# A change to a kernel

A Trainium2 kernel in Tile. Each change is traced through the code before it is run; then its result is given, and at the end why.

## The inputs

From the reference program:

~~~python
kernel_name = 'mk_conv_preact_d2_conv_nchw128_261b6a'
~~~

The reference program's inputs, by name, type and shape:

~~~text
x: float32 [8, 128, 128, 128]
L0_conv_temp_f: float32 [8, 1, 1]
L0_conv_w1: float32 [8, 128, 1, 1]
L0_conv_b1: float32 [8]
L0_conv_bn_gamma: float32 [8]
L0_conv_bn_beta: float32 [8]
L0_conv_bn_mean: float32 [8]
L0_conv_bn_var: float32 [8]
L0_conv_w2: float32 [128, 8, 1, 1]
L0_conv_b2: float32 [128]
L0_conv_projf_w: float32 [128, 256, 1, 1]
L0_conv_temp_s: float32 [8, 1, 1]
L0_conv_q1_w: float32 [128, 128, 1, 1]
L0_conv_q1_b: float32 [128]
L0_conv_k1_w: float32 [128, 128, 1, 1]
L0_conv_k1_b: float32 [128]
L0_conv_v1_w: float32 [128, 128, 1, 1]
L0_conv_v1_b: float32 [128]
L0_conv_q3_w: float32 [64, 2, 3, 3]
L0_conv_q5_w: float32 [64, 2, 5, 5]
L0_conv_k3_w: float32 [64, 2, 3, 3]
L0_conv_k5_w: float32 [64, 2, 5, 5]
L0_conv_v3_w: float32 [64, 2, 3, 3]
L0_conv_v5_w: float32 [64, 2, 5, 5]
L0_conv_c3_w: float32 [64, 2, 3, 3]
L0_conv_c5_w: float32 [64, 2, 5, 5]
L0_conv_projs_w: float32 [128, 256, 1, 1]
L1_conv_W_in: float32 [128, 512]
L1_conv_conv_w: float32 [256, 4]
L1_conv_conv_b: float32 [256]
L1_conv_W_xproj: float32 [256, 40]
L1_conv_W_dt: float32 [8, 256]
L1_conv_b_dt: float32 [256]
L1_conv_A_log: float32 [256, 16]
L1_conv_D_param: float32 [256]
L1_conv_W_out: float32 [256, 128]
~~~

## The kernel

This version passes the check below. Parts that the changes do not touch are left out, as marked.

~~~python
from contextlib import ExitStack
import numpy as np
import concourse.bass as bass
import concourse.tile as tile
from concourse import mybir
from concourse._compat import with_exitstack
F32 = mybir.dt.float32
AF = mybir.ActivationFunctionType
ALU = mybir.AluOpType
AX = mybir.AxisListType
PSUM = bass.MemoryType.PSUM
DRAM = bass.MemoryType.DRAM
B, C, H, W = 8, 128, 128, 128
HW = H * W
NH, HD = 8, 16
NG = C // 2
NK = C // 16
NU = 65
DI, DS, DR = 256, 16, 8
NORM_EPS = 1e-5
L2_EPS = 1e-12
GR = 33
PL = GR * GR
T = 512
_CONSTS = [
# ... lines 26 to 57 left out
    sel = np.zeros((128, 2, 4, 128))
# ... lines 59 to 69 left out
_WPACK = ["q", "k", "v", "pf1", "pf2", "ps1", "ps2"]
def _layout(a):
# ... lines 72 to 99 left out
    wx = np.zeros((128, 2, 128), np.float32)
# ... lines 101 to 104 left out
    o["gath"] = np.tile(np.eye(32, dtype=np.float32), (4, 1))
# ... lines 106 to 110 left out
class InOrder:
    def __init__(self, tc, engine):
        self.tc, self.engine, self.last = tc, engine, None
    def __getattr__(self, name):
        method = getattr(self.engine, name)
        def call(*args, **kwargs):
            made = method(*args, **kwargs)
            if self.last is not None:
                after = mybir.DependencyInfo(mybir.DependencyClass.NoSync, mybir.DependencyReason.DATA)
                self.tc.add_manual_dep(made.ins, self.last, after, reason="in order")
            self.last = made.ins.name
            return made
        return call
@with_exitstack
def tile_kernel(ctx: ExitStack, tc: tile.TileContext, I: dict, out: bass.AP):
    nc = tc.nc
    dram = ctx.enter_context(tc.tile_pool(name="dram", bufs=1, space=DRAM))
    last = ctx.enter_context(tc.tile_pool(name="last", bufs=1))
    layer0 = ctx.enter_context(ExitStack())
    keep = layer0.enter_context(tc.tile_pool(name="keep", bufs=1))
    def scratch(name, shape):
        return dram.tile(shape, F32, name=name)
    XN = scratch("XN", [B, C, HW])
    XR = scratch("XR", [B, C, HW])
    PQKVX = [scratch(f"P{n}", [B, C, 16, PL]) for n in "qkvx"]
    R1 = scratch("R1", [B, NK, HW])
    OFL = scratch("OFL", [B, C, HW])
    VS = scratch("VS", [B, NG, 128, 256])
    LS = scratch("LS", [B, NG, 128, 256])
    X1 = scratch("X1", [B, C, HW])
    cst = keep.tile([128, len(_CONSTS) * 128], F32, name="cst")
    nc.sync.dma_start(cst, I["consts"])
    def const(name, n=1):
        i = _CONSTS.index(name)
        return cst[:, i * 128 : (i + n) * 128]
    eye = const("ident")
    wp = keep.tile([128, len(_WPACK) * 128 + NK], F32, name="wp")
    nc.scalar.dma_start(wp, I["wpack"])
    def weight(name):
        i = _WPACK.index(name)
        return wp[:, i * 128 : (i + 1) * 128]
    w1T = wp[:, len(_WPACK) * 128 :]
    cvec = keep.tile([128, 5], F32, name="cvec")
    nc.scalar.dma_start(cvec, I["cvec"])
    eps = keep.tile([128, 1], F32, name="eps")
    nc.vector.memset(eps, NORM_EPS)
    rF = keep.tile([128, B], F32, name="rF")
    aS = keep.tile([128, B, HD], F32, name="aS")
    aF = keep.tile([128, B, 256], F32, name="aF")
    gn1 = last.tile([128, B, 2], F32, name="gn1")
    def group_norm(pool, psum, stats, scale, shift):
        mv = pool.tile([128, 2], F32, name="gn_mv")
        nc.vector.bn_aggr(mv, stats)
        gm = psum.tile([128, 512], F32, name="gn_gm", tag="ps")
        nc.tensor.matmul(gm[:, 0:1], lhsT=const("group4"), rhs=mv[:, 0:1], start=True, stop=True)
        d = pool.tile([128, 2], F32, name="gn_d")
        nc.vector.tensor_copy(d[:, 0:1], gm[:, 0:1])
        v = pool.tile([128, 1], F32, name="gn_v")
        nc.vector.tensor_tensor(d[:, 1:2], mv[:, 0:1], d[:, 0:1], ALU.subtract)
        nc.vector.scalar_tensor_tensor(v, d[:, 1:2], d[:, 1:2], mv[:, 1:2], ALU.mult, ALU.add)
        gv = psum.tile([128, 512], F32, name="gn_gv", tag="ps")
        nc.tensor.matmul(gv[:, 0:1], lhsT=const("group4"), rhs=v, start=True, stop=True)
        sd = pool.tile([128, 1], F32, name="gn_sd")
# ... lines 174 to 177 left out
    def attention(pool, psum, gram, r_row, r_col, temp):
        s = pool.tile([128, 128], F32, name="at_s")
        nc.vector.tensor_scalar(s, gram, r_row, None, ALU.mult)
        tp = psum.tile([128, 512], F32, name="at_t", tag="ps")
        nc.tensor.transpose(tp[:, :128], s, eye)
        a = pool.tile([128, 128], F32, name="at_a")
# ... lines 184 to 186 left out
        mx = pool.tile([128, 1], F32, name="at_m")
        nc.vector.tensor_reduce(mx, a, AX.X, ALU.max, negate=True)
        sm = pool.tile([128, 1], F32, name="at_sum")
        e = pool.tile([128, 128], F32, name="at_e")
        nc.scalar.activation(e, a, AF.Exp, bias=mx, accum_out=sm)
# ... lines 192 to 194 left out
    with tc.tile_pool(name="a_x", bufs=4) as xp_, tc.tile_pool(name="a_p", bufs=5) as pp_, tc.tile_pool(
        name="a_t", bufs=2
    ) as tp_, tc.tile_pool(name="a_s", bufs=2) as sp_, tc.tile_pool(name="a_ps", bufs=8, space=PSUM) as psum:
        XQ = HW // 4
        planes = {}
        for b in range(B):
            xts = [xp_.tile([128, XQ], F32, name="xt") for _ in range(4)]
            st = sp_.tile([128, 32, 6], F32, name="st")
# ... lines 203 to 206 left out
            ss = sp_.tile([128, 2], F32, name="ss")
            mv = group_norm(sp_, psum, st.rearrange("p a b -> p (a b)"), ss[:, 0:1], ss[:, 1:2])
            m = sp_.tile([128, 2], F32, name="m")
# ... lines 210 to 217 left out
            def group(R):
                q = min(R, 31) // 8
                if R == 8 * q:
                    nr = 9 if q == 3 else 8
                    for n in "qkvx":
                        t = planes[n] = pp_.tile([128, 4, 4, 9, GR], F32, name=f"p{n}", tag="planes")
# ... lines 224 to 238 left out
                for n in range(3):
                    ps = psum.tile([128, 4, W], F32, name="a_mm", tag="ps")
# ... lines 241 to 263 left out
            for i in range(HW // px):
# ... lines 265 to 277 left out
                r1 = tp_.tile([NK, px], F32, name="r1")
                for j in range(px // 512):
                    ps = psum.tile([128, 512], F32, name="a_mr", tag="ps")
# ... lines 281 to 286 left out
    with tc.tile_pool(name="b_x", bufs=1) as xp_, tc.tile_pool(name="b_g", bufs=1) as gp_, tc.tile_pool(
        name="b_w", bufs=3
    ) as wk, tc.tile_pool(name="b_s", bufs=2) as sp_, tc.tile_pool(name="b_ps", bufs=8, space=PSUM) as psum:
        xh = xp_.tile([128, C, W], F32, name="xh")
        w2 = gp_.tile([13 * (NK + 1), 13 * C], F32, name="w2")
        nc.sync.dma_start(w2, I["w2blk"])
        bn = gp_.tile([128, 5, NK], F32, name="bn")
        nc.sync.dma_start(bn.rearrange("p a k -> p (a k)"), I["bn"].partition_broadcast(128))
        bs = gp_.tile([128, 2, NK], F32, name="bs")
# ... lines 296 to 301 left out
        R = gp_.tile([128, NU, NK + 1], F32, name="R")
        nc.vector.memset(R, 1.0)
        tcm, cm, sm, sneg = const("tc"), const("cm"), const("sm"), const("sneg")
        for b in range(B):
# ... lines 306 to 308 left out
            r1h = sp_.tile([128, NK, W], F32, name="r1h")
            nc.scalar.dma_start(r1h, R1[b].rearrange("k (h w) -> h k w", w=W))
            for q in range(2):
                yp = psum.tile([128, 4, 128], F32, name="r_y", tag="ps")
                for k in range(4):
                    nc.tensor.matmul(yp[:, k, :], lhsT=r1h[:, 4 * q + k, :], rhs=tcm, start=True, stop=True)
                ys = wk.tile([128, 4, 128], F32, name="ys")
                nc.scalar.copy(ys, yp)
                rp = psum.tile([128, 512], F32, name="r_x", tag="ps")
# ... lines 318 to 326 left out
            G = gp_.tile([128, NU, C], F32, name="G")
            Gf = G.rearrange("p s c -> p (s c)")
            n13 = 13 * (NK + 1)
            for u in range(5):
                tp = psum.tile([128, 512], F32, name="r_t", tag="ps")
                nc.tensor.transpose(tp[:n13, :128], R[:, u * 13 : (u + 1) * 13, :].rearrange("p s k -> p (s k)"), eye)
                rt = wk.tile([n13, 128], F32, name="rt")
                nc.vector.tensor_copy(rt, tp[:n13, :128])
                for c0 in range(0, 13 * C, 512):
                    n = min(512, 13 * C - c0)
                    gp = psum.tile([128, 512], F32, name="r_g", tag="ps")
                    nc.tensor.matmul(gp[:, :n], lhsT=rt, rhs=w2[:, c0 : c0 + n], start=True, stop=True)
                    nc.scalar.activation(Gf[:, u * 13 * C + c0 : u * 13 * C + c0 + n], gp[:, :n], AF.Sigmoid)
            gram = psum.tile([128, 512], F32, name="f_gram", tag="ps")
            for d in (1, 0):
                xr = xp_.tile([128, C, 64], F32, name="xr")
# ... lines 343 to 351 left out
            fp = psum.tile([128, 512], F32, name="f_t", tag="ps")
# ... lines 353 to 356 left out
            def fft_y(g):
                yp = psum.tile([128, 4, 128], F32, name="x_y", tag="ps")
                for c in range(4):
                    nc.tensor.matmul(yp[:, c, :], lhsT=xh[:, 4 * g + c, :], rhs=tcm, start=True, stop=True)
                ys = wk.tile([128, 4, 128], F32, name="ys")
                nc.scalar.copy(ys, yp)
                live["y", g] = ys
            def fft_x(g):
                ys = live.pop(("y", g))
                xs = psum.tile([128, 4, 128], F32, name="x_x", tag="ps")
# ... lines 367 to 371 left out
                pr = wk.tile([128, 4, 128], F32, name="pr")
# ... lines 373 to 378 left out
            def fft_q(g):
                pr = live.pop(("p", g))
                qs = wk.tile([128, 2, 4, 128], F32, name="qs")
                for i in range(2):
                    qp = psum.tile([128, 2, 2, 128], F32, name="x_q", tag="ps")
# ... lines 384 to 394 left out
            def fft_o(g):
                qs = live.pop(("q", g))
                op = psum.tile([128, 4, 128], F32, name="x_o", tag="ps")
                nc.tensor.matmul(op, lhsT=const("a1"), rhs=qs[:, 0], start=True, stop=False)
                nc.tensor.matmul(op, lhsT=const("a2"), rhs=qs[:, 1], start=False, stop=True)
                if g % 2 == 0:
                    live["o"] = wk.tile([128, 8, 128], F32, name="ya")
                ya = live["o"]
                nc.scalar.activation(ya[:, 4 * (g % 2) : 4 * (g % 2) + 4, :], op, AF.Abs)
                if g % 2:
                    c0 = 4 * (g - 1)
                    nc.gpsimd.dma_start(OFL[b, c0 : c0 + 8].rearrange("c (h w) -> h c w", w=W), ya)
# ... lines 407 to 410 left out
    with tc.tile_pool(name="c_w", bufs=1) as cw_, tc.tile_pool(name="c_qk", bufs=1) as qkp, tc.tile_pool(
        name="c_x", bufs=3
    ) as srcp, tc.tile_pool(name="c_v", bufs=6) as vp_, tc.tile_pool(name="c_s", bufs=2) as sp_, tc.tile_pool(
        name="c_ps", bufs=6, space=PSUM
    ) as psum, tc.tile_pool(name="c_gr", bufs=1, space=PSUM) as gps_:
        taps = cw_.tile([128, NG // 4, 4, 4, 32], F32, name="taps")
# ... lines 417 to 422 left out
        def conv(b, cv, gq, use):
            src = srcp.tile([128, 2, PL], F32, name="src")
            for f in range(2):
                nc.sync.dma_start(src[:, f, :], PQKVX[cv][b + f, 8 * gq : 8 * gq + 8].rearrange("c n s -> (c n) s"))
            grid = src.rearrange("p f (i j) -> p f i j", j=GR)
            banks = [psum.tile([128, 2, 256], F32, name="c_mm", tag="ps") for _ in range(4)]
            for o in range(4):
                for r in range(4):
                    rs = slice(32 * r, 32 * r + 32)
                    for s in range(4):
                        y0, x0 = 8 * s + o // 2, o % 2
                        nc.tensor.matmul(
                            banks[r][32 * s : 32 * s + 32].rearrange("p f (i j) -> p f i j", j=32),
                            lhsT=taps[rs, gq, cv, o, :], rhs=grid[rs, :, y0 : y0 + 8, x0 : x0 + 32],
                            start=(o == 0), stop=(o == 3),
                        )
            for r in range(4):
                use(cv, 4 * gq + r, banks[r])
        def squares(cv, g, ps):
            for f in range(2):
                junk = sp_.tile([128, 256], F32, name="junk")
                nc.scalar.activation(junk, ps[:, f], AF.Square, accum_out=sq[:, f, cv, g : g + 1])
        def use_q(cv, g, ps):
            squares(cv, g, ps)
            nc.vector.tensor_scalar(qm[:, 0, g % HD], ps, ofkind[:, 0:1], None, ALU.mult)
            nc.vector.tensor_scalar(qm[:, 1, g % HD], ps, ofkind[:, 1:2], None, ALU.mult)
        def use_k(cv, g, ps):
            squares(cv, g, ps)
            nc.vector.tensor_copy(kk[:, g % HD], ps)
        def use_v(cv, g, ps):
            o = vp_.tile([128, 2, 256], F32, name="vst")
            if g % 2:
                nc.scalar.copy(o, ps)
            else:
                nc.vector.tensor_copy(o, ps)
            nc.scalar.dma_start((VS if cv == 2 else LS)[b : b + 2, g].rearrange("f p n -> p f n"), o)
        for b in range(0, B, 2):
            sq = sp_.tile([128, 2, 2, NG], F32, name="sq")
            at = gps_.tile([128, 2, 3, HD], F32, name="c_at")
            for blk in range(4):
                qm = qkp.tile([128, 2, HD, 2, 256], F32, name="qm")
                kk = qkp.tile([128, HD, 2, 256], F32, name="kk")
                for gq in range(4 * blk, 4 * blk + 4):
                    for cv, use in ((0, use_q), (2, use_v), (1, use_k)):
                        conv(b, cv, gq, use)
                for f in range(2):
                    gram = gps_.tile([128, HD], F32, name="c_gram")
                    for n in range(256):
                        j = n % 4
                        nc.tensor.matmul(
                            gram[32 * j : 32 * j + 32, :], lhsT=qm[:, :, :, f, n].rearrange("p a g -> p (a g)"),
                            rhs=kk[:, :, f, n], start=(n < 4), stop=(n >= 252),
                        )
                    gs = sp_.tile([128, HD], F32, name="gs")
                    nc.vector.tensor_copy(gs, gram)
                    js, gb = slice(32 * blk, 32 * blk + 32), slice(HD * blk, HD * blk + HD)
                    nc.tensor.matmul(at[js, f, 0], lhsT=sums4, rhs=gs, start=True, stop=True)
                    for n in range(2):
                        nc.tensor.matmul(at[js, f, 1 + n], lhsT=kinds, rhs=sq[:, f, n, gb], start=True, stop=True)
                for gq in range(4 * blk, 4 * blk + 4):
                    conv(b, 3, gq, use_v)
            for f in range(2):
                rn = sp_.tile([128, 2, HD], F32, name="rn")
                nc.scalar.activation(rn, at[:, f, 1:3], AF.Sqrt)
                nc.vector.tensor_scalar(rn, rn, L2_EPS, None, ALU.max)
                nc.vector.reciprocal(rn, rn)
                rq = sp_.tile([128, 1], F32, name="rq")
                nc.vector.tensor_tensor(rn[:, 0], rn[:, 0], same16, ALU.mult)
                nc.vector.tensor_reduce(rq, rn[:, 0], AX.X, ALU.add)
                a = sp_.tile([128, HD], F32, name="at_a")
                nc.vector.tensor_tensor(a, at[:, f, 0], rn[:, 1], ALU.mult)
                nc.vector.tensor_scalar(a, a, rq, cvec[:, 4:5], ALU.mult, ALU.mult)
                mx = sp_.tile([128, 1], F32, name="at_m")
                nc.vector.tensor_reduce(mx, a, AX.X, ALU.max, negate=True)
                sm = sp_.tile([128, 1], F32, name="at_sum")
                nc.scalar.activation(a, a, AF.Exp, bias=mx, accum_out=sm)
                nc.vector.reciprocal(sm, sm)
                nc.vector.tensor_scalar(aS[:, b + f, :], a, sm, None, ALU.mult)
    with tc.tile_pool(name="d_o", bufs=1) as op_, tc.tile_pool(name="d_v", bufs=2) as vp_, tc.tile_pool(
        name="d_k", bufs=3
    ) as kp, tc.tile_pool(
        name="d_w", bufs=3
    ) as wk, tc.tile_pool(name="d_s", bufs=2) as sp_, tc.tile_pool(name="d_ps", bufs=8, space=PSUM) as psum:
        RB = 4
        of = op_.tile([128, W, RB, H // RB], F32, name="of")
        for b in range(B):
            ab = sp_.tile([128, 128], F32, name="ab")
            nc.vector.tensor_tensor(
                ab.rearrange("p (a g) -> p a g", g=HD), const("blocks").rearrange("p (a g) -> p a g", g=HD),
                aS[:, b, :].unsqueeze(1).to_broadcast([128, NH, HD]), ALU.mult,
            )
            mp = psum.tile([128, 512], F32, name="d_m", tag="ps")
            nc.tensor.matmul(mp[:, :128], lhsT=ab, rhs=weight("ps1"), start=True, stop=True)
            mT = sp_.tile([128, 128], F32, name="mT")
            nc.vector.tensor_copy(mT, mp[:, :128])
            st = sp_.tile([128, 32, 6], F32, name="st")
            live = {}
            def mix(i):
                xn = kp.tile([128, RB, W], F32, name="d_xn")
                nc.sync.dma_start(xn.rearrange("p h w -> p (h w)"), XN[b, :, i * RB * W : (i + 1) * RB * W])
                ker = kp.tile([128, RB, 3, 128], F32, name="ker")
                nc.sync.dma_start(ker, I["ker"][:, i * RB : (i + 1) * RB])
                pq = wk.tile([128, RB, 256], F32, name="pq")
                for j in range(0, RB, 2):
                    ps = psum.tile([128, 2, 256], F32, name="d_a", tag="ps")
                    for r in range(2):
                        nc.tensor.matmul(ps[:, r, :], lhsT=xn[:, j + r, :], rhs=aF[:, b, :], start=True, stop=True)
                    nc.vector.tensor_copy(pq[:, j : j + 2, :], ps)
                live[i] = (pq, ker)
            def back(i):
                pq, ker = live.pop(i)
                sq = wk.tile([128, RB, 2, 128], F32, name="sq")
                for j in range(0, RB, 2):
                    ps = psum.tile([128, 2, 256], F32, name="d_b", tag="ps")
                    for r in range(2):
                        kr = ker[:, j + r].rearrange("p t m -> p (t m)")
                        nc.tensor.matmul(ps[:, r, :], lhsT=pq[:, j + r, 0:128], rhs=kr[:, 128:384], start=True, stop=False)
                        nc.tensor.matmul(ps[:, r, :], lhsT=pq[:, j + r, 128:256], rhs=kr[:, 0:256], start=False, stop=True)
                    nc.scalar.activation(sq[:, j : j + 2], ps.rearrange("p r (t m) -> p r t m", t=2), AF.Square)
                nc.gpsimd.tensor_tensor(sq[:, :, 0, :], sq[:, :, 0, :], sq[:, :, 1, :], ALU.add)
                nc.scalar.activation(
                    of[:, :, :, i].rearrange("p m e -> p e m"), sq[:, :, 0, :], AF.Sqrt
# ... lines 545 to 553 left out
            for i in range(HW // 512):
                px = slice(i * 512, (i + 1) * 512)
                ld = {}
                for name, frm in (("of", OFL), ("x", I["x"])):
                    ld[name] = wk.tile([128, 512], F32, name=f"d_{name}")
                    nc.sync.dma_start(ld[name], frm[b, :, px])
                if i % 4 == 0:
                    for name, frm in (("vs", VS), ("ls", LS)):
                        band[name] = vp_.tile([128, 16, 4, 32], F32, name=f"d_{name}")
# ... lines 563 to 570 left out
                ps = psum.tile([128, 512], F32, name="d_p", tag="ps")
                by4 = ps.rearrange("p (n j) -> p n j", j=32)
                nc.tensor.matmul(ps, lhsT=weight("pf2"), rhs=ld["of"], start=True, stop=False)
                nc.tensor.matmul(by4, lhsT=mT, rhs=ld["vs"], start=False, stop=False)
                nc.tensor.matmul(by4, lhsT=weight("ps2"), rhs=ld["ls"], start=False, stop=False)
                nc.tensor.matmul(ps, lhsT=weight("pf1"), rhs=off[:, px], start=False, stop=True)
                x1 = wk.tile([128, 512], F32, name="x1")
                nat = [t.rearrange("p (y j e) -> p y e j", y=4, e=4) for t in (x1, ld["x"])]
                nc.vector.tensor_tensor(nat[0], ps.rearrange("p (y e j) -> p y e j", y=4, e=4), nat[1], ALU.add)
                nc.vector.bn_stats(st[:, i, :], x1)
                nc.gpsimd.dma_start(X1[b, :, px], x1)
            group_norm(sp_, psum, st.rearrange("p a b -> p (a b)"), gn1[:, b, 0:1], gn1[:, b, 1:2])
    layer0.close()
    NCH = HW // T
    NQ, NM, NR, NBK = 4, 4, 32, DI // 32
    QR = 32
    with tc.tile_pool(name="e_c", bufs=1) as cp, tc.tile_pool(name="e_w", bufs=2) as wk, tc.tile_pool(
        name="e_h", bufs=3
    ) as hp, tc.tile_pool(name="e_d", bufs=3, space=DRAM) as dp, tc.tile_pool(
        name="e_y", bufs=1, space=PSUM
    ) as yps, tc.tile_pool(name="e_b", bufs=2, space=PSUM) as bps, tc.tile_pool(
        name="e_a", bufs=1, space=PSUM
    ) as hbp, tc.tile_pool(name="e_g", bufs=2, space=PSUM) as psum:
        sel = cp.tile([128, 2, NM, 128], F32, name="sel")
        nc.sync.dma_start(sel.rearrange("p a n d -> p (a n d)"), I["sel"])
        gath = cp.tile([128, NR], F32, name="gath")
        nc.sync.dma_start(gath, I["gath"])
        win = cp.tile([128, 2 * DI], F32, name="win")
        nc.sync.dma_start(win, I["win"])
        wx = cp.tile([128, 2, 128], F32, name="wx")
        nc.sync.dma_start(wx.rearrange("p a n -> p (a n)"), I["wx"])
        wdt = cp.tile([128, DI], F32, name="wdt")
        nc.sync.dma_start(wdt, I["wdt"])
        wout = cp.tile([128, 2, C], F32, name="wout")
        nc.sync.dma_start(wout.rearrange("p a c -> p (a c)"), I["wout"])
        dv = cp.tile([128, 6], F32, name="dv")
        nc.sync.dma_start(dv, I["dvec"])
        conv_b, b_dt, d_par = dv[:, 0:2], dv[:, 2:4], dv[:, 4:6]
        dg = cp.tile([128, 2, 128], F32, name="dg")
        nc.sync.dma_start(dg[:, 0, :], I["consts"][:, 0:128])
        nc.vector.tensor_scalar(dg[:, 1, :], dg[:, 0, :], d_par[:, 1:2], None, ALU.mult)
        nc.vector.tensor_scalar(dg[:, 0, :], dg[:, 0, :], d_par[:, 0:1], None, ALU.mult)
        A = cp.tile([128, NM, NBK], F32, name="A")
        nc.sync.dma_start(A.rearrange("p m k -> p (m k)"), I["alog"])
        nc.scalar.activation(A, A, AF.Exp)
        nc.vector.tensor_scalar(A, A, -1.0, None, ALU.mult)
        wf = cp.tile([128, 4, DI], F32, name="wf")
        nc.sync.dma_start(wf.rearrange("p a d -> p (a d)"), I["cw"].partition_broadcast(128))
        for k in range(4):
            nc.vector.tensor_tensor(wf[:, k, :], wf[:, k, :], win[:, 0:DI], ALU.mult)
        state = cp.tile([128, NM, NBK], F32, name="state")
        ch = {}
        total = B * NCH
        RT = T // W
        image = {}
        def load(i):
            b, k = divmod(i, NCH)
            xin = wk.tile([128, T], F32, name="xin", bufs=3)
            nc.sync.dma_start(xin, X1[b, :, k * T : (k + 1) * T])
            ch[i] = {"xin": xin}
        def rows_of(b, r0):
            t = wk.tile([128, W, QR], F32, name="acc")
            nc.sync.dma_start(t, X1[b].rearrange("c (w h) -> c w h", h=H)[:, :, r0 : r0 + QR])
            image[b, r0] = t
        pe, dve, act, gps = (InOrder(tc, e) for e in (nc.tensor, nc.vector, nc.scalar, nc.gpsimd))
        def spread(i, j, m):
            ps = (psum if j else bps).tile([128, T], F32, name="e_bc", tag="ps" if j else "bp")
            pe.matmul(ps, lhsT=sel[:, j, m, :], rhs=ch[i]["dbl"], start=True, stop=True)
            ch[i]["bc"[j], m] = ps
        def spread_c(i, m):
            t = wk.tile([128, T], F32, name="crep", bufs=4)
            act.copy(t, ch[i]["c", m])
            ch[i]["c", m] = t
        def repeat(i, what, h):
            t = wk.tile([128, 4, T], F32, name=f"{what}rep", bufs=4)
            d = ch[i][what + "d"][h]
            for q in range(NQ):
                nc.sync.dma_start(t[q * NR : (q + 1) * NR], d.rearrange("(k r) t -> r k t", r=NR))
            ch[i][what, h] = t
        def norm(i):
            b, k = divmod(i, NCH)
            c = ch[i]
            u = c["u"] = wk.tile([128, 3 + T], F32, name="u")
            act.activation(u[:, 3:], c["xin"], AF.Identity, bias=gn1[:, b, 1:2], scale=gn1[:, b, 0:1])
            if k:
                act.copy(u[:, 0:3], ch[i - 1]["u"][:, T : T + 3])
            else:
                gps.memset(u[:, 0:3], 0.0)
            c["xc"] = wk.tile([128, 2, T], F32, name="xc")
            c["sz"] = wk.tile([128, 2, T], F32, name="sz")
            c["dl"] = wk.tile([128, 2, T], F32, name="dl", bufs=1)
            c["du"] = wk.tile([128, 2, T], F32, name="du", bufs=1)
            c["dld"] = dp.tile([2, 128, T], F32, name="dld")
            c["dud"] = dp.tile([2, 128, T], F32, name="dud")
        def conv(i, h):
            c = ch[i]
            ps = c["xcp", h] = psum.tile([128, T], F32, name="e_xc", tag="ps")
            for t in range(4):
                pe.matmul(
                    ps, lhsT=wf[:, t, h * 128 : (h + 1) * 128], rhs=c["u"][:, t : t + T], start=(t == 0), stop=(t == 3)
                )
        def conv_act(i, h):
            c = ch[i]
            act.activation(c["xc"][:, h, :], c.pop(("xcp", h)), AF.Silu, bias=conv_b[:, h : h + 1])
        def gate(i, h):
            c = ch[i]
            ps = psum.tile([128, T], F32, name="e_z", tag="ps")
            pe.matmul(ps, lhsT=win[:, DI + h * 128 : DI + (h + 1) * 128], rhs=c["u"][:, 3:], start=True, stop=True)
            act.activation(c["sz"][:, h, :], ps, AF.Silu)
        def xproj(i):
            c = ch[i]
            ps = c["xp"] = psum.tile([128, T], F32, name="e_x", tag="ps")
            for h in range(2):
                pe.matmul(ps, lhsT=wx[:, h, :], rhs=c["xc"][:, h, :], start=(h == 0), stop=(h == 1))
        def xproj_act(i):
            c = ch[i]
            c["dbl"] = wk.tile([128, T], F32, name="dbl")
            act.copy(c["dbl"], c.pop("xp"))
        def step_size(i, h):
            c = ch[i]
            ps = c["dp", h] = psum.tile([128, T], F32, name="e_dt", tag="ps")
            pe.matmul(ps, lhsT=wdt[:, h * 128 : (h + 1) * 128], rhs=c["dbl"], start=True, stop=True)
        def step_size_act(i, h):
            c = ch[i]
            act.activation(c["dl"][:, h, :], c.pop(("dp", h)), AF.Softplus, bias=b_dt[:, h : h + 1])
        def drive(i):
            c = ch[i]
            gps.tensor_tensor(c["du"], c["dl"], c["xc"], ALU.mult)
            for what in ("dl", "du"):
                nc.sync.dma_start(c[what + "d"].rearrange("h p t -> p h t"), c[what])
                for h in range(2):
                    repeat(i, what, h)
        def gated(i):
            c = ch[i]
            c["yt"] = wk.tile([128, 2, T], F32, name="yt", bufs=1)
            dve.tensor_tensor(c["yt"], c.pop("y"), c["sz"], ALU.mult)
        def project(i):
            c = ch[i]
            ps = c["o"] = psum.tile([128, T], F32, name="e_o", tag="ps")
            for h in range(2):
                pe.matmul(ps, lhsT=wout[:, h, :], rhs=c["yt"][:, h, :], start=(h == 0), stop=(h == 1))
        def residual(i):
            b, k = divmod(i, NCH)
            r = k * RT % QR
            acc = image[b, k * RT - r]
            o = acc[:, :, r : r + RT].rearrange("p w h -> p h w")
            dve.tensor_tensor(o, ch[i].pop("o").rearrange("p (h w) -> p h w", w=W), o, ALU.add)
            if r + RT == QR:
                to = out[b].rearrange("c (w h) -> c w h", h=H)[:, :, k * RT - r : k * RT - r + QR]
                nc.scalar.dma_start(to, image.pop((b, k * RT - r)))
        def skip(i):
            c = ch[i]
            c["y"] = yps.tile([128, 2, T], F32, name="y")
            for h in range(2):
                for j in range(4):
                    js = slice(j * NR, (j + 1) * NR)
                    pe.matmul(
                        c["y"][js, h, :], lhsT=dg[:, h, js], rhs=c["xc"][:, h, :],
                        start=True, stop=False, skip_group_check=True,
                    )
        ST = 16
        def where(n):
            i, s = divmod(n, ST)
            return i, s // 4, s % 4
        dAs, hss, hcs = {}, {}, {}
        def decay(n):
            i, m, g = where(n)
            for j in range(2):
                kk = 2 * g + j
                dA = hp.tile([128, T], F32, name="dA", bufs=6)
                act.activation(dA, ch[i]["dl", g // 2][:, kk % 4, :], AF.Exp, scale=A[:, m, kk : kk + 1])
                dAs[n, j] = dA
        def scan(n):
            i, m, g = where(n)
            hb = hbp.tile([128, 2, T], F32, name="hb")
            du = ch[i]["du", g // 2][:, 2 * (g % 2) : 2 * (g % 2) + 2, :]
            dve.tensor_tensor(hb, ch[i]["b", m].unsqueeze(1).to_broadcast([128, 2, T]), du, ALU.mult)
            hs = hss[n] = hp.tile([128, 2, T], F32, name="hs")
            for j in range(2):
                h0 = state[:, m, 2 * g + j : 2 * g + j + 1] if i % NCH else 0.0
                dve.tensor_tensor_scan(hs[:, j, :], dAs.pop((n, j)), hb[:, j, :], h0, ALU.mult, ALU.add)
            hc = hcs[n] = hp.tile([128, 2, T], F32, name="hc", bufs=5)
            gps.tensor_tensor(hc, hs, ch[i]["c", m].unsqueeze(1).to_broadcast([128, 2, T]), ALU.mult)
        def keep_state(n):
            i, m, g = where(n)
            act.copy(state[:, m, 2 * g : 2 * g + 2], hss.pop(n)[:, :, T - 1])
        def add(n):
            i, m, g = where(n)
            for j in range(4):
                pe.matmul(
                    ch[i]["y"][j * NR : (j + 1) * NR, g // 2, :], lhsT=gath, rhs=hcs[n - 1 + j // 2][:, j % 2, :],
                    start=False, stop=(m == NM - 1), skip_group_check=True,
                )
            del hcs[n - 1], hcs[n]
        def prepare(i):
            return {
                0: [lambda: norm(i)],
                2: [lambda: conv(i, 0)],
                4: [lambda: conv(i, 1)],
                5: [lambda: conv_act(i, 0), lambda: conv_act(i, 1), lambda: gate(i, 0), lambda: gate(i, 1)],
                6: [lambda: xproj(i)],
                7: [lambda: xproj_act(i), lambda: step_size(i, 0), lambda: step_size(i, 1)],
                8: [lambda: step_size_act(i, 0), lambda: step_size_act(i, 1), lambda: drive(i)],
                12: [lambda: spread(i, 0, 0)],
                14: [lambda: spread(i, 1, 0), lambda: spread_c(i, 0)],
            }
        load(0)
        load(1)
        for fs in prepare(0).values():
            for f in fs:
                f()
        decay(0)
        decay(1)
        for n in range(total * ST):
            i, s = divmod(n, ST)
            b, k = divmod(i, NCH)
            if s == 0:
                if i + 2 < total:
                    load(i + 2)
                if k * RT % QR == 0:
                    rows_of(b, k * RT)
                ahead = prepare(i + 1) if i + 1 < total else {}
            if n:
                keep_state(n - 1)
            if n + 2 < total * ST:
                decay(n + 2)
            scan(n)
            if s % 4 == 0 and s < 12:
                spread(i, 0, s // 4 + 1)
            if s % 4 == 2 and s < 12:
                spread(i, 1, s // 4 + 1)
                spread_c(i, s // 4 + 1)
            if n and s % 2 == 0:
                add(n - 1)
            if s == 1:
                if i:
                    gated(i - 1)
                    project(i - 1)
                skip(i)
            if s == 3 and i:
                residual(i - 1)
            for f in ahead.get(s, ()):
                f()
        add(total * ST - 1)
        gated(total - 1)
        project(total - 1)
        residual(total - 1)
def kernel(**inputs):
    import concourse.bacc as bacc
    from concourse.bass_utils import run_bass_kernel_spmd
    nc = bacc.Bacc("TRN2", target_bir_lowering=False, num_devices=1)
    arrays, ins = {}, {}
    for name, a in _layout(inputs).items():
        arrays[f"in_{name}"] = a
        ins[name] = nc.dram_tensor(f"in_{name}", a.shape, mybir.dt.from_np(a.dtype), kind="ExternalInput").ap()
    out = nc.dram_tensor("out_0", (B, C, HW), F32, kind="ExternalOutput").ap()
    with tile.TileContext(nc) as tc:
        tile_kernel(tc, ins, out)
    r = run_bass_kernel_spmd(nc, [arrays], core_ids=[0])
    return r.results[0]["out_0"].reshape(B, C, H, W)
~~~

## The check

Each version is built for the chip and then run in the instruction-level simulator with its race detector on. The run must end, and the outputs must be finite and agree with the reference within bounds. A version can fail by a data race, a semaphore race, a deadlock, NaN or inf, wrong values, a read of memory that it has not written, or a refusal by the build. The simulator fills memory that was never written with NaN and refuses most reads of bytes that still belong to an earlier tile. Tile gives a tile its slot at its first write; tiles of one tag take their slots in the order in which the code first writes them, while other ready work may be reordered; a deadlock over slots is found when the kernel is built.

## Change 1, to the kernel above

~~~diff
--- before.py
+++ after.py
@@ -589,8 +589,8 @@
     ) as hp, tc.tile_pool(name="e_d", bufs=3, space=DRAM) as dp, tc.tile_pool(
         name="e_y", bufs=1, space=PSUM
     ) as yps, tc.tile_pool(name="e_b", bufs=2, space=PSUM) as bps, tc.tile_pool(
-        name="e_a", bufs=1, space=PSUM
-    ) as hbp, tc.tile_pool(name="e_g", bufs=2, space=PSUM) as psum:
+        name="e_a", bufs=2, space=PSUM
+    ) as hbp, tc.tile_pool(name="e_g", bufs=1, space=PSUM) as psum:
         sel = cp.tile([128, 2, NM, 128], F32, name="sel")
         nc.sync.dma_start(sel.rearrange("p a n d -> p (a n d)"), I["sel"])
         gath = cp.tile([128, NR], F32, name="gath")
@@ -625,7 +625,7 @@
         image = {}
         def load(i):
             b, k = divmod(i, NCH)
-            xin = wk.tile([128, T], F32, name="xin", bufs=3)
+            xin = wk.tile([128, T], F32, name="xin", bufs=2)
             nc.sync.dma_start(xin, X1[b, :, k * T : (k + 1) * T])
             ch[i] = {"xin": xin}
         def rows_of(b, r0):
@@ -633,20 +633,14 @@
             nc.sync.dma_start(t, X1[b].rearrange("c (w h) -> c w h", h=H)[:, :, r0 : r0 + QR])
             image[b, r0] = t
         pe, dve, act, gps = (InOrder(tc, e) for e in (nc.tensor, nc.vector, nc.scalar, nc.gpsimd))
-        def spread(i, j, m):
-            ps = (psum if j else bps).tile([128, T], F32, name="e_bc", tag="ps" if j else "bp")
-            pe.matmul(ps, lhsT=sel[:, j, m, :], rhs=ch[i]["dbl"], start=True, stop=True)
-            ch[i]["bc"[j], m] = ps
-        def spread_c(i, m):
-            t = wk.tile([128, T], F32, name="crep", bufs=4)
-            act.copy(t, ch[i]["c", m])
-            ch[i]["c", m] = t
-        def repeat(i, what, h):
-            t = wk.tile([128, 4, T], F32, name=f"{what}rep", bufs=4)
-            d = ch[i][what + "d"][h]
-            for q in range(NQ):
-                nc.sync.dma_start(t[q * NR : (q + 1) * NR], d.rearrange("(k r) t -> r k t", r=NR))
-            ch[i][what, h] = t
+        ST = 16
+        SHARED = (0, 2)
+        def where(n):
+            i, s = divmod(n, ST)
+            h, m, g = s // 8, s // 2 % 4, s % 2
+            return i, h, m, g, g == 1 and m in SHARED
+        def there(i):
+            return 0 <= i < total
         def norm(i):
             b, k = divmod(i, NCH)
             c = ch[i]
@@ -658,163 +652,205 @@
                 gps.memset(u[:, 0:3], 0.0)
             c["xc"] = wk.tile([128, 2, T], F32, name="xc")
             c["sz"] = wk.tile([128, 2, T], F32, name="sz")
-            c["dl"] = wk.tile([128, 2, T], F32, name="dl", bufs=1)
-            c["du"] = wk.tile([128, 2, T], F32, name="du", bufs=1)
-            c["dld"] = dp.tile([2, 128, T], F32, name="dld")
-            c["dud"] = dp.tile([2, 128, T], F32, name="dud")
         def conv(i, h):
             c = ch[i]
-            ps = c["xcp", h] = psum.tile([128, T], F32, name="e_xc", tag="ps")
+            ps = psum.tile([128, T], F32, name="e_xc", tag="ps")
             for t in range(4):
                 pe.matmul(
                     ps, lhsT=wf[:, t, h * 128 : (h + 1) * 128], rhs=c["u"][:, t : t + T], start=(t == 0), stop=(t == 3)
                 )
-        def conv_act(i, h):
-            c = ch[i]
-            act.activation(c["xc"][:, h, :], c.pop(("xcp", h)), AF.Silu, bias=conv_b[:, h : h + 1])
+            act.activation(c["xc"][:, h, :], ps, AF.Identity, bias=conv_b[:, h : h + 1])
         def gate(i, h):
             c = ch[i]
             ps = psum.tile([128, T], F32, name="e_z", tag="ps")
             pe.matmul(ps, lhsT=win[:, DI + h * 128 : DI + (h + 1) * 128], rhs=c["u"][:, 3:], start=True, stop=True)
-            act.activation(c["sz"][:, h, :], ps, AF.Silu)
+            act.copy(c["sz"][:, h, :], ps)
+        def silu(i):
+            for t in ("xc", "sz"):
+                act.activation(ch[i][t], ch[i][t], AF.Silu)
         def xproj(i):
             c = ch[i]
-            ps = c["xp"] = psum.tile([128, T], F32, name="e_x", tag="ps")
+            ps = psum.tile([128, T], F32, name="e_x", tag="ps")
             for h in range(2):
                 pe.matmul(ps, lhsT=wx[:, h, :], rhs=c["xc"][:, h, :], start=(h == 0), stop=(h == 1))
-        def xproj_act(i):
-            c = ch[i]
             c["dbl"] = wk.tile([128, T], F32, name="dbl")
-            act.copy(c["dbl"], c.pop("xp"))
-        def step_size(i, h):
-            c = ch[i]
-            ps = c["dp", h] = psum.tile([128, T], F32, name="e_dt", tag="ps")
-            pe.matmul(ps, lhsT=wdt[:, h * 128 : (h + 1) * 128], rhs=c["dbl"], start=True, stop=True)
-        def step_size_act(i, h):
-            c = ch[i]
-            act.activation(c["dl"][:, h, :], c.pop(("dp", h)), AF.Softplus, bias=b_dt[:, h : h + 1])
+            act.copy(c["dbl"], ps)
+        def step_sizes(i):
+            c = ch[i]
+            c["dl"] = wk.tile([128, 2, T], F32, name="dl", bufs=1)
+            for h in range(2):
+                ps = psum.tile([128, T], F32, name="e_dt", tag="ps")
+                pe.matmul(ps, lhsT=wdt[:, h * 128 : (h + 1) * 128], rhs=c["dbl"], start=True, stop=True)
+                act.activation(c["dl"][:, h, :], ps, AF.Softplus, bias=b_dt[:, h : h + 1])
         def drive(i):
             c = ch[i]
+            c["du"] = wk.tile([128, 2, T], F32, name="du", bufs=1)
             gps.tensor_tensor(c["du"], c["dl"], c["xc"], ALU.mult)
+            d = {}
             for what in ("dl", "du"):
-                nc.sync.dma_start(c[what + "d"].rearrange("h p t -> p h t"), c[what])
-                for h in range(2):
-                    repeat(i, what, h)
+                d[what] = dp.tile([2, 128, T], F32, name=what + "d")
+                nc.sync.dma_start(d[what].rearrange("h p t -> p h t"), c.pop(what))
+            for h in range(2):
+                for what in ("dl", "du"):
+                    t = wk.tile([128, 4, T], F32, name=f"{what}rep", bufs=3)
+                    for q in range(NQ):
+                        nc.sync.dma_start(t[q * NR : (q + 1) * NR], d[what][h].rearrange("(k r) t -> r k t", r=NR))
+                    c[what, h] = t
+        def spread_b(i, h, m):
+            ps = bps.tile([128, T], F32, name="e_b", tag="bp")
+            pe.matmul(ps, lhsT=sel[:, 0, m, :], rhs=ch[i]["dbl"], start=True, stop=True)
+            ch[i]["b", h, m] = ps
+        def share_b(i, m):
+            t = ch[i]["bs", m] = wk.tile([128, T], F32, name="brep")
+            act.copy(t, ch[i]["b", 0, m])
+        def spread_c(i, m):
+            ps = psum.tile([128, T], F32, name="e_cs", tag="ps")
+            pe.matmul(ps, lhsT=sel[:, 1, m, :], rhs=ch[i]["dbl"], start=True, stop=True)
+            t = ch[i]["c", m] = wk.tile([128, T], F32, name="crep", bufs=4)
+            act.copy(t, ps)
+        dAs, hbs, hss, hcs = {}, {}, {}, {}
+        def decay(n):
+            i, h, m, g, shared = where(n)
+            if shared:
+                both = hbp.tile([128, 2, T], F32, name="dAp", tag="hb")
+            for j in range(2):
+                kk = 4 * h + 2 * g + j
+                dA = both[:, j, :] if shared else hp.tile([128, T], F32, name="dA", bufs=6)
+                act.activation(dA, ch[i]["dl", h][:, kk % 4, :], AF.Exp, scale=A[:, m, kk : kk + 1])
+                dAs[n, j] = dA
+        def product(n):
+            i, h, m, g, shared = where(n)
+            du = ch[i]["du", h][:, 2 * g : 2 * g + 2, :]
+            if shared:
+                hb = hp.tile([128, 2, T], F32, name="hbs", bufs=2)
+                gps.tensor_tensor(hb, ch[i]["bs", m].unsqueeze(1).to_broadcast([128, 2, T]), du, ALU.mult)
+            else:
+                hb = hbp.tile([128, 2, T], F32, name="hb", tag="hb")
+                dve.tensor_tensor(hb, ch[i]["b", h, m].unsqueeze(1).to_broadcast([128, 2, T]), du, ALU.mult)
+            hbs[n] = hb
+        def scan(n):
+            i, h, m, g, _ = where(n)
+            hb = hbs.pop(n)
+            hs = hss[n] = hp.tile([128, 2, T], F32, name="hs")
+            for j in range(2):
+                kk = 4 * h + 2 * g + j
+                h0 = state[:, m, kk : kk + 1] if i % NCH else 0.0
+                dve.tensor_tensor_scan(hs[:, j, :], dAs.pop((n, j)), hb[:, j, :], h0, ALU.mult, ALU.add)
+        def keep_state(n):
+            i, h, m, g, _ = where(n)
+            act.copy(state[:, m, 4 * h + 2 * g : 4 * h + 2 * g + 2], hss.pop(n)[:, :, T - 1])
+        def weigh(n):
+            i, h, m, g, _ = where(n)
+            hc = hcs[n] = hp.tile([128, 2, T], F32, name="hc", bufs=5)
+            gps.tensor_tensor(hc, hss[n], ch[i]["c", m].unsqueeze(1).to_broadcast([128, 2, T]), ALU.mult)
+        def skip(i, h):
+            c = ch[i]
+            c["y", h] = yps.tile([128, T], F32, name="y")
+            for j in range(4):
+                js = slice(j * NR, (j + 1) * NR)
+                pe.matmul(
+                    c["y", h][js, :], lhsT=dg[:, h, js], rhs=c["xc"][:, h, :], start=True, stop=False, skip_group_check=True
+                )
+        def add(n):
+            i, h, m, g, _ = where(n)
+            for j in range(4):
+                pe.matmul(
+                    ch[i]["y", h][j * NR : (j + 1) * NR, :], lhsT=gath, rhs=hcs[n + j // 2][:, j % 2, :],
+                    start=False, stop=(m == NM - 1), skip_group_check=True,
+                )
+            del hcs[n], hcs[n + 1]
+        def leave(i, h):
+            c = ch[i]
+            if h == 0:
+                c["ys"] = wk.tile([128, 2, T], F32, name="ys", bufs=1)
+            act.copy(c["ys"][:, h, :], c.pop(("y", h)))
         def gated(i):
             c = ch[i]
-            c["yt"] = wk.tile([128, 2, T], F32, name="yt", bufs=1)
-            dve.tensor_tensor(c["yt"], c.pop("y"), c["sz"], ALU.mult)
+            gps.tensor_tensor(c["ys"], c["ys"], c["sz"], ALU.mult)
         def project(i):
             c = ch[i]
-            ps = c["o"] = psum.tile([128, T], F32, name="e_o", tag="ps")
+            ps = psum.tile([128, T], F32, name="e_o", tag="ps")
             for h in range(2):
-                pe.matmul(ps, lhsT=wout[:, h, :], rhs=c["yt"][:, h, :], start=(h == 0), stop=(h == 1))
+                pe.matmul(ps, lhsT=wout[:, h, :], rhs=c["ys"][:, h, :], start=(h == 0), stop=(h == 1))
+            c["eo"] = wk.tile([128, T], F32, name="eo", bufs=1)
+            act.copy(c["eo"], ps)
         def residual(i):
             b, k = divmod(i, NCH)
             r = k * RT % QR
             acc = image[b, k * RT - r]
             o = acc[:, :, r : r + RT].rearrange("p w h -> p h w")
-            dve.tensor_tensor(o, ch[i].pop("o").rearrange("p (h w) -> p h w", w=W), o, ALU.add)
+            gps.tensor_tensor(o, ch[i].pop("eo").rearrange("p (h w) -> p h w", w=W), o, ALU.add)
             if r + RT == QR:
                 to = out[b].rearrange("c (w h) -> c w h", h=H)[:, :, k * RT - r : k * RT - r + QR]
                 nc.scalar.dma_start(to, image.pop((b, k * RT - r)))
-        def skip(i):
-            c = ch[i]
-            c["y"] = yps.tile([128, 2, T], F32, name="y")
-            for h in range(2):
-                for j in range(4):
-                    js = slice(j * NR, (j + 1) * NR)
-                    pe.matmul(
-                        c["y"][js, h, :], lhsT=dg[:, h, js], rhs=c["xc"][:, h, :],
-                        start=True, stop=False, skip_group_check=True,
-                    )
-        ST = 16
-        def where(n):
+        beside = [
+            (0, 0, lambda i: spread_c(i, 1)),
+            (0, 1, norm),
+            (1, 0, lambda i: spread_b(i, 0, 2)),
+            (1, -1, lambda i: add(ST * i + 14)),
+            (1, 1, lambda i: conv(i, 0)),
+            (2, 0, lambda i: share_b(i, 2)),
+            (2, 0, lambda i: spread_c(i, 2)),
+            (2, -1, lambda i: leave(i, 1)),
+            (2, 0, lambda i: skip(i, 0)),
+            (3, 0, lambda i: spread_b(i, 0, 3)),
+            (3, 0, lambda i: add(ST * i)),
+            (3, -1, gated),
+            (3, 1, lambda i: conv(i, 1)),
+            (4, 0, lambda i: spread_c(i, 3)),
+            (5, 0, lambda i: spread_b(i, 1, 0)),
+            (5, 0, lambda i: add(ST * i + 2)),
+            (5, 1, lambda i: gate(i, 0)),
+            (5, 1, lambda i: gate(i, 1)),
+            (5, 1, silu),
+            (6, 1, xproj),
+            (7, 0, lambda i: spread_b(i, 1, 1)),
+            (7, 0, lambda i: add(ST * i + 4)),
+            (7, 1, step_sizes),
+            (7, 1, drive),
+            (8, -1, project),
+            (9, 0, lambda i: spread_b(i, 1, 2)),
+            (9, 0, lambda i: add(ST * i + 6)),
+            (9, -1, residual),
+            (10, 0, lambda i: leave(i, 0)),
+            (10, 0, lambda i: skip(i, 1)),
+            (11, 0, lambda i: spread_b(i, 1, 3)),
+            (11, 0, lambda i: add(ST * i + 8)),
+            (13, 1, lambda i: spread_b(i, 0, 0)),
+            (13, 0, lambda i: add(ST * i + 10)),
+            (14, 1, lambda i: spread_c(i, 0)),
+            (14, 1, lambda i: share_b(i, 0)),
+            (15, 1, lambda i: spread_b(i, 0, 1)),
+            (15, 0, lambda i: add(ST * i + 12)),
+        ]
+        load(0)
+        for n in range(-ST, (total + 1) * ST):
             i, s = divmod(n, ST)
-            return i, s // 4, s % 4
-        dAs, hss, hcs = {}, {}, {}
-        def decay(n):
-            i, m, g = where(n)
-            for j in range(2):
-                kk = 2 * g + j
-                dA = hp.tile([128, T], F32, name="dA", bufs=6)
-                act.activation(dA, ch[i]["dl", g // 2][:, kk % 4, :], AF.Exp, scale=A[:, m, kk : kk + 1])
-                dAs[n, j] = dA
-        def scan(n):
-            i, m, g = where(n)
-            hb = hbp.tile([128, 2, T], F32, name="hb")
-            du = ch[i]["du", g // 2][:, 2 * (g % 2) : 2 * (g % 2) + 2, :]
-            dve.tensor_tensor(hb, ch[i]["b", m].unsqueeze(1).to_broadcast([128, 2, T]), du, ALU.mult)
-            hs = hss[n] = hp.tile([128, 2, T], F32, name="hs")
-            for j in range(2):
-                h0 = state[:, m, 2 * g + j : 2 * g + j + 1] if i % NCH else 0.0
-                dve.tensor_tensor_scan(hs[:, j, :], dAs.pop((n, j)), hb[:, j, :], h0, ALU.mult, ALU.add)
-            hc = hcs[n] = hp.tile([128, 2, T], F32, name="hc", bufs=5)
-            gps.tensor_tensor(hc, hs, ch[i]["c", m].unsqueeze(1).to_broadcast([128, 2, T]), ALU.mult)
-        def keep_state(n):
-            i, m, g = where(n)
-            act.copy(state[:, m, 2 * g : 2 * g + 2], hss.pop(n)[:, :, T - 1])
-        def add(n):
-            i, m, g = where(n)
-            for j in range(4):
-                pe.matmul(
-                    ch[i]["y"][j * NR : (j + 1) * NR, g // 2, :], lhsT=gath, rhs=hcs[n - 1 + j // 2][:, j % 2, :],
-                    start=False, stop=(m == NM - 1), skip_group_check=True,
-                )
-            del hcs[n - 1], hcs[n]
-        def prepare(i):
-            return {
-                0: [lambda: norm(i)],
-                2: [lambda: conv(i, 0)],
-                4: [lambda: conv(i, 1)],
-                5: [lambda: conv_act(i, 0), lambda: conv_act(i, 1), lambda: gate(i, 0), lambda: gate(i, 1)],
-                6: [lambda: xproj(i)],
-                7: [lambda: xproj_act(i), lambda: step_size(i, 0), lambda: step_size(i, 1)],
-                8: [lambda: step_size_act(i, 0), lambda: step_size_act(i, 1), lambda: drive(i)],
-                12: [lambda: spread(i, 0, 0)],
-                14: [lambda: spread(i, 1, 0), lambda: spread_c(i, 0)],
-            }
-        load(0)
-        load(1)
-        for fs in prepare(0).values():
-            for f in fs:
-                f()
-        decay(0)
-        decay(1)
-        for n in range(total * ST):
-            i, s = divmod(n, ST)
-            b, k = divmod(i, NCH)
             if s == 0:
-                if i + 2 < total:
+                if there(i + 2):
                     load(i + 2)
-                if k * RT % QR == 0:
-                    rows_of(b, k * RT)
-                ahead = prepare(i + 1) if i + 1 < total else {}
-            if n:
+                elif i == -1:
+                    load(1)
+                if there(i) and i % NCH * RT % QR == 0:
+                    rows_of(i // NCH, i % NCH * RT)
+            if there((n - 1) // ST):
                 keep_state(n - 1)
-            if n + 2 < total * ST:
-                decay(n + 2)
-            scan(n)
-            if s % 4 == 0 and s < 12:
-                spread(i, 0, s // 4 + 1)
-            if s % 4 == 2 and s < 12:
-                spread(i, 1, s // 4 + 1)
-                spread_c(i, s // 4 + 1)
-            if n and s % 2 == 0:
-                add(n - 1)
-            if s == 1:
-                if i:
-                    gated(i - 1)
-                    project(i - 1)
-                skip(i)
-            if s == 3 and i:
-                residual(i - 1)
-            for f in ahead.get(s, ()):
-                f()
-        add(total * ST - 1)
-        gated(total - 1)
-        project(total - 1)
-        residual(total - 1)
+            for ahead in (1, 2):
+                m = n + ahead
+                if there(m // ST) and where(m)[-1] == (ahead == 1):
+                    decay(m)
+            if there((n + 1) // ST) and not where(n + 1)[-1]:
+                product(n + 1)
+            if there((n + 2) // ST) and where(n + 2)[-1]:
+                product(n + 2)
+            if there(i):
+                scan(n)
+                weigh(n)
+            for step, rel, f in beside:
+                if step == s and there(i + rel):
+                    f(i + rel)
+            if s == ST - 1:
+                ch.pop(i - 1, None)
 def kernel(**inputs):
     import concourse.bacc as bacc
     from concourse.bass_utils import run_bass_kernel_spmd
~~~

### Trace

1. Hunks in the diff's order.
 - Pools: `e_a` goes from 1 to 2 bufs and `e_g` from 2 to 1.
 - `xin` goes from 3 to 2 bufs.
 - `spread`, `spread_c` and `repeat` are removed. `ST`, `SHARED`, a new `where` (h, m, g, shared) and `there` come in.
 - `norm` no longer makes dl, du, dld and dud.
 - `conv` and `gate` evacuate linearly, and `silu` works in place. `xproj`, `step_sizes` and `drive` are regrouped, with `dlrep`/`durep` at 3 bufs.
 - New: `spread_b` (tag bp), `share_b` (`brep`), and `decay` writing either `dA` or a PSUM `dAp` of tag hb. `product`, `weigh`, per-half `skip`/`add`, `leave` (`ys`) and `eo` are also new.
 - The driver becomes the table `beside` over n from -16 to (total+1)*16-1.

2. PSUM space. `y` is `[128, T]`, one bank with 1 buf. bp takes 2 banks, hb takes 2 bufs of 4096 bytes, which is 4 banks, and ps takes 1. The sum is 1+2+4+1 = 8 banks, exactly full.

3. SBUF in bytes per partition, since the old total is near 208 KiB.
 - cp: 4096+128+2048+1024+1024+1024+24+1024+128+4096+128 = 14744.
 - Old wk: 6144+32768+8192+65536+4120+8192+8192+4096+4096+4096+4096 = 149528.
 - Old hp: 12288+12288+20480 = 45056. The old sum is 209328.
 - Changes: xin -2048, the two rep tags -16384, `brep` +4096, `eo` +2048, `hbs` +8192; `ys` replaces `yt`. The net is -4096, so 205232 plus small padding and gn1. That is under about 208 KiB.

4. Tag hb, 2 slots. Step n makes exactly one tile, for n+1: `decay(n+1)` if shared, else `product(n+1)`. Shared s are 1, 5, 9 and 13.
 - n=-1 makes hb for 0. n=0 makes dAp for 1. n=1 makes hb for 2 in slot 0, last read by `scan(0)` one step earlier.
 - Middle: n=8 makes dAp for 9, replacing the tile of 7, read by `scan(7)`. Last: `there((n + 1) // ST)` stops it.
 - The reader always precedes the new write in code, and every compute engine here follows code order through `InOrder`. No cycle forms.

5. Are the scan's operands always ready and legal? For unshared n, `decay(n)` is at n-2 and `product(n)` at n-1. For shared n, `product(n)` is at n-2 and `decay(n)` at n-1. For n=0, `decay(0)` runs at n=-2 and `product(0)` at n=-1. For n=1, `product(1)` runs at n=-1 and `decay(1)` at n=0. The Trainium skill (PSUM page) says a VectorE instruction given two PSUM tensors reads the second as zeros. An unshared scan has dA in SBUF and hb in PSUM; a shared one has dAp in PSUM and `hbs` in SBUF. One PSUM input each time.

6. GpSimd cannot touch PSUM, so each `gps` operand is checked. `product` reads `ch[i]["bs", m]` (brep, SBUF) and durep, and writes hbs. `weigh` uses hs and crep, and `drive` uses dl and xc. `gated` works on ys, filled by `act.copy(c["ys"][:, h, :], ...)`, and sz. `residual` reads eo, filled by `act.copy(c["eo"], ps)`. All are SBUF.

7. Tag bp, 2 slots, in order 00 (s13 of the previous chunk), 01 (s15), 02 (s1), 03 (s3), 10 (s5), 11 (s7), 12 (s9), 13 (s11).
 - 02 replaces 00: readers are `share_b` at s14 and `product(0)` at s15, both earlier.
 - 03 at s3 replaces 01, read by products 2 and 3 at steps 1 and 2.
 - 10 at s5 replaces 02, read by `share_b` at s2 and `product(4)` at step 3.
 - 11 at s7 replaces 03, read at steps 5 and 6. 12 replaces 10, read at 7. 13 replaces 11, read at 9 and 10.
 - Next 00 at s13 replaces 12, read at 11. Next 01 at s15 replaces 13, read at 13 and 14.
 
8. `brep`, 2 slots: bs0 is made at s14 and read by `product(1)` at s15 and `product(9)` at step 7. bs2 is made at s2 and read at steps 3 and 11. Next bs0 at s14 reuses the first after step 7. `hbs` is made every fourth step and each is read two steps later, so 2 slots suffice.

9. `crep`, 4 slots: c0 at s14, c1 at s0, c2 at s2, c3 at s4. Last reads are weigh 9, 11, 13 and 15, and the replacements come at s14, then next s0, s2 and s4. First reads are weigh 0, 2, 4 and 6, each after its write.

10. Rep tags cut to 3: can `drive(i+1)` at s7 of chunk i wait on a future reader? It makes two per tag. The first takes the slot of (i-1, h=1), long finished. The second takes (i, h=0): dl last read by `decay(7)` at step 5, du by `product(7)` at step 6. Both lie before s7. `decay(0)` of i+1 comes at s14, after the loads. The string keys "dl" and "du" are popped, while the readers use tuple keys.

11. dA, 6 slots: step n adds two for n+2 while n and n+1 may be live, six at most. hc, 5 slots: `add(n)` runs at n+3 (0 at s3, 8 at s11, 14 at next s1), so four are live. hs, 3 slots: `keep_state(n)` at n+1 closes each.

12. The single y bank. In s2 the table order is `leave(i-1, 1)` then `skip(i, 0)`, and `add(14)` ran at s1. Half 0 collects adds at s3, 5, 7 and 9, leaves at s10, and then `skip(i, 1)` starts. Adds follow at s11, 13, 15 and next s1. Each `start=True` covers its own 32-partition quadrant of that bank, so no group clears another's bits. `add(n)` maps quadrant j to `hcs[n + j // 2][:, j % 2]`, matching kk = 4h+2g+j.

13. The one `ps` slot: each of conv, gate, xproj, step_sizes, spread_c and project evacuates on `act` before the next such tile is written in code. Both engines keep that order, so it serializes without a cycle.

14. Chunk-level tiles.
 - xin: load(2) at i=0 reuses xin(0), read by norm(0) at n=-16. The `elif` for `load(1)` is never reached, because `there(1)` already loads it.
 - xc(i+2) is first written at s1 of i+1, after `skip(i, 1)` at s10 of i. sz(i+2) at s5 of i+1 follows `gated(i)` at s3.
 - dbl(i+2) at s6 of i+1 follows spread_b(i,1,3) at s11 of i. u needs chunk i-1 only, kept until s15 of i.
 - ys: project at s8 precedes the next `leave` at s10. eo: s8 then s9. In-place `silu` at s5 follows conv at s1, s3 and both gates, so both halves are written.

15. State and ends. `scan` for chunk i reads state columns kept at step n+1 of chunk i-1, and chunks with i % NCH == 0 use 0.0. At i=total only the rel -1 entries run, finishing add, leave, gated, project and residual. `keep_state` for the last n still runs. The output store fires at residual of chunk total-1; `ch.pop(i - 1)` comes after it. `image` is filled at s0 of chunk i and first used at s9 of i+1, with 2 acc slots over eight-chunk periods.

16. Forecast. No fault was met. The riskiest new access is the ACT write of `dAp` into the rotating hb banks beside the DVE reads. It is closed by one hb-tag tile per step, whose predecessor two back was read by `scan(n-1)`. Builder behaviour for the in-place Silu and the full eight banks leaves slight doubt. A pass is expected.

Verdict before the run: it passes the check (chance of passing: 93 in 100).

### Result

The version passed the check. It also gave the right result on a Trainium2 chip.

## Why change 1 passed

A near version deadlocked:

~~~text
DeadlockException: Deadlock detected!
Tile acc_64744 (needed by I-64745, InstDMACopy from kernel.py::633) is waiting for a slot of tag 'acc' (without tag= or offset=, a tile's tag is its name) of pool 'e_w' (bufs=2); all of that tag's slots are held by acc_59328, acc_62029.
Tile e_cs_59715 (needed by I-59716, InstMatmult from kernel.py::117) is waiting for a slot of tag 'ps' of pool 'e_g' (bufs=1); all of that tag's slots are held by e_xc_59695.
Tile xz_59676 (needed by I-59700, InstActivation from kernel.py::117) is waiting for a slot of tag 'xz' (without tag= or offset=, a tile's tag is its name) of pool 'e_w' (bufs=2); all of that tag's slots are held by xz_59250, xz_59349.
[cut]
~~~

From that version to this one (the hunks that bear on the fault; 2 others are left out):

~~~diff
--- before.py
+++ after.py
@@ -651,5 +651,6 @@
             else:
                 gps.memset(u[:, 0:3], 0.0)
-            c["xz"] = wk.tile([128, 4, T], F32, name="xz")
+            c["xc"] = wk.tile([128, 2, T], F32, name="xc")
+            c["sz"] = wk.tile([128, 2, T], F32, name="sz")
         def conv(i, h):
             c = ch[i]
@@ -659,17 +660,18 @@
                     ps, lhsT=wf[:, t, h * 128 : (h + 1) * 128], rhs=c["u"][:, t : t + T], start=(t == 0), stop=(t == 3)
                 )
-            act.activation(c["xz"][:, h, :], ps, AF.Identity, bias=conv_b[:, h : h + 1])
+            act.activation(c["xc"][:, h, :], ps, AF.Identity, bias=conv_b[:, h : h + 1])
         def gate(i, h):
             c = ch[i]
             ps = psum.tile([128, T], F32, name="e_z", tag="ps")
             pe.matmul(ps, lhsT=win[:, DI + h * 128 : DI + (h + 1) * 128], rhs=c["u"][:, 3:], start=True, stop=True)
-            act.copy(c["xz"][:, 2 + h, :], ps)
+            act.copy(c["sz"][:, h, :], ps)
         def silu(i):
-            act.activation(ch[i]["xz"], ch[i]["xz"], AF.Silu)
+            for t in ("xc", "sz"):
+                act.activation(ch[i][t], ch[i][t], AF.Silu)
         def xproj(i):
             c = ch[i]
             ps = psum.tile([128, T], F32, name="e_x", tag="ps")
             for h in range(2):
-                pe.matmul(ps, lhsT=wx[:, h, :], rhs=c["xz"][:, h, :], start=(h == 0), stop=(h == 1))
+                pe.matmul(ps, lhsT=wx[:, h, :], rhs=c["xc"][:, h, :], start=(h == 0), stop=(h == 1))
             c["dbl"] = wk.tile([128, T], F32, name="dbl")
             act.copy(c["dbl"], ps)
@@ -765,5 +767,5 @@
         def gated(i):
             c = ch[i]
-            gps.tensor_tensor(c["ys"], c["ys"], c["xz"][:, 2:4, :], ALU.mult)
+            gps.tensor_tensor(c["ys"], c["ys"], c["sz"], ALU.mult)
         def project(i):
             c = ch[i]
~~~

The place where the two versions differ is reuse of the two-slot tiles that carry a chunk from `conv` to `gated`. `gated(i-1)` runs at s3 of chunk i, behind `leave(i-1, 1)` at s2; `conv(i+1, 0)` writes its first half already at s1. Here `c["xc"]` and `c["sz"]` are separate. `xc` of chunk i-1 was last read by `skip(i-1, 1)` at s10 of the chunk before, so s1 finds a slot. `sz` of chunk i+1 is first written by `gate` at s5, after `gated(i-1)` at s3.

The near version held both in `xz`. Its first write, the Identity activation at s1, needed the slot of chunk i-1, which `gated` still had to read. `gated` needs `ys`, filled by `leave` on ACT, and `InOrder` places that copy behind the blocked activation: a cycle.

The message shows this: `xz_59676` waits with both slots held by `xz_59250` and `xz_59349`, and `e_cs_59715` waits for the one `ps` bank held by `e_xc_59695`, the unevacuated conv result. The `acc` wait is likely downstream, since `residual` follows `gated`. That a slot is taken at first write comes from the check's text; that it is freed only after its last access, here `gated`'s read, is how Tile releases a tile, and the check's text does not state it; the ACT order comes from the code.

The trace in hindsight. Step 14 decided it: "sz(i+2) at s5 of i+1 follows gated(i) at s3", with `xc` closed by `skip(i, 1)` at s10. Both match the table. Recounted: 8 PSUM banks; 14744 + 149528 + 45056 = 209328 bytes, less 4096 is 205232; the bp, hb, `crep`, rep and hc rotations agree. Step 13 closes the single `ps` bank quickly; the near run shows that bank stuck behind a slot wait, though not as its origin. Step 16 ranks `dAp` as riskiest, while the slot margin between s1, s3 and s5 was the place a neighbour broke. The result settles its doubts on in-place Silu and eight full banks.

To carry over. When a software-pipelined schedule merges or splits tiles of one tag, compare the step of each tile's first write with the step of the last read of the tile whose slot it takes, and check whether that reader depends on an engine ordered behind the write.
